# A change to a kernel

A Trainium2 kernel in Tile for eight cores. Each change is traced through the code before it is run; then its result is given, and at the end why.

## The inputs

From the reference program:

~~~python
kernel_name = 'mk_conv_preact_d2_conv_nchw64_d5a6e7'
~~~

The reference program's inputs, by name, type and shape, before any split over the cores:

~~~text
x: bfloat16 [8, 64, 256, 256]
L0_conv_w_LL: bfloat16 [64, 64]
L0_conv_b_LL: bfloat16 [64]
L0_conv_w_LH: bfloat16 [64, 64]
L0_conv_b_LH: bfloat16 [64]
L0_conv_w_HL: bfloat16 [64, 64]
L0_conv_b_HL: bfloat16 [64]
L0_conv_w_HH: bfloat16 [64, 64]
L0_conv_b_HH: bfloat16 [64]
L1_conv_weights1: bfloat16 [64, 64, 32, 32]
L1_conv_weights2: bfloat16 [64, 64, 32, 32]
~~~

## The kernel

This version passes the check below.

~~~python
import math
import ml_dtypes
import numpy as np
from concourse import bass, mybir
from concourse.libnrt import ArmIdentity
from concourse.kernels.custom_comms.operand import get_peer_info
_CORES = ("core_a", "core_b", "hbm")
_RANK_ARM = {a.logical: a for a in (ArmIdentity(k, n=128) for k in range(128))}
BF = mybir.dt.bfloat16
F32 = mybir.dt.float32
ALU = mybir.AluOpType
ACT = mybir.ActivationFunctionType
NB = 8
XR = 6
def input_shard_spec():
    return {
        "x": (None, None, _CORES, None),
        "L1_conv_weights1": (None, None, None, _CORES),
        "L1_conv_weights2": (None, None, None, _CORES),
    }
def _tables():
    n = np.arange(256)
    end = (n == 0) | (n == 255)
    eps_n = np.where(end, 1.0, 2.0)
    low = np.arange(32)
    kk = np.concatenate([low, 224 + low])
    eps_k = np.where((kk == 0) | (kk == 255), 1.0, 2.0)
    cos_l = np.cos(np.pi * n[:, None] * low[None, :] / 255.0)
    cos_k = np.cos(np.pi * n[:, None] * kk[None, :] / 255.0)
    dwf = eps_n[:, None] * cos_l
    dw = np.stack([dwf, dwf[n ^ 1]], 1).reshape(2, 128, 64).transpose(1, 0, 2)
    dh = (eps_n[:, None] * cos_k).reshape(128, 2, 64)
    ck = (cos_k * eps_k[None, :]).T.reshape(2, 2, 16, 128, 2).transpose(1, 0, 2, 4, 3)
    cl = (cos_l * np.where(low == 0, 1.0, 2.0)[None, :]).T
    bf = ml_dtypes.bfloat16
    sgn = np.array([1.0, -1.0])
    mix = np.zeros((2, 64, 2, 2, 2, 64), np.float32)
    bc = np.zeros((4, 2, 2), np.float32)
    for s2 in range(2):
        for a in range(2):
            for eh in range(2):
                for ew in range(2):
                    mix[s2, :, a, eh, ew, :] = 0.25 * sgn[s2 * eh] * sgn[a * ew] * np.eye(64)
                    bc[2 * a + s2, eh, ew] = 0.5 * sgn[s2 * eh] * sgn[a * ew]
    w1 = np.zeros((128, 774), np.float32)
    w1[:, 0:512] = mix.reshape(128, 512)
    w1[:, 512:640] = np.eye(128)
    w1[:4, 640:644] = bc.reshape(4, 4)
    w2 = np.zeros((128, 640), np.float32)
    w1[:, 646:774] = dw.reshape(128, 128)
    w2[:, 0:128] = dh.reshape(128, 128)
    w2[:64, 128:384] = ck.reshape(64, 256)
    w2[:32, 384:640] = cl
    f = np.zeros((128, 260), np.float32)
    p = np.arange(128)
    f[:, 0:128] = ((p[:, None] % 64) // 2 == (p[None, :] % 64) // 2)
    for q in range(128):
        if q % 32 < 16:
            f[q, 128 + q % 2] = 1.0 / 32.0
            f[q, 130 + q % 2] = 1.0 / (32.0 * 4096.0)
    same = (p[:, None] % 64) == (p[None, :] % 64)
    f[:, 132:260] = 255.0 * 255.0 * same * np.where((p[:, None] >= 64) & (p[None, :] >= 64), -1.0, 1.0)
    dc = np.zeros((8, 128, 2), np.float32)
    dc[0, :, 1] = 1.0
    dc[0, :64, 0] = 510.0 * 510.0
    return w1.astype(bf), w2.astype(bf), f, dc
def kernel(tc, ins, outs):
    nc = tc.nc
    out = outs[0]
    x = ins["x"]
    pid = nc.partition_id()
    t_w1, t_w2, t_f, t_dc = _tables()
    d_w1 = nc.inline_tensor(t_w1, name="tab_w1")
    d_w2 = nc.inline_tensor(t_w2, name="tab_w2")
    d_f = nc.inline_tensor(t_f, name="tab_f")
    d_dc = nc.inline_tensor(t_dc, name="tab_dc")
    with (
        tc.tile_pool(name="cst", bufs=1) as cst,
        tc.tile_pool(name="wk", bufs=2) as wk,
        tc.tile_pool(name="one", bufs=1) as one,
        tc.tile_pool(name="pb", bufs=2, space=bass.MemoryType.PSUM) as pb,
        tc.tile_pool(name="ps", bufs=2, space=bass.MemoryType.PSUM) as ps,
    ):
        w1t = cst.tile([128, 774], BF, name="w1t")
        w2t = cst.tile([128, 640], BF, name="w2t")
        fc = cst.tile([128, 260], F32, name="fc")
        dcm = cst.tile([128, 2], F32, name="dcm")
        wl1 = cst.tile([128, 64, 128], BF, name="wl1")
        wm = cst.tile([128, 2, 128], F32, name="wm")
        wsum = cst.tile([128, 128], F32, name="wsum")
        bconst = cst.tile([128, 2], F32, name="bconst")
        wn = cst.tile([128, 2, 64], BF, name="wn")
        eps_t = cst.tile([128, 1], F32, name="eps_t")
        b4 = cst.tile([4, 64], BF, name="b4")
        csrc = cst.tile([1, 64], BF, name="csrc")
        cdst = cst.tile([8, NB, 64], BF, name="cdst")
        xb = [cst.tile([128, 16, 256], BF, name=f"xb{i}") for i in range(XR)]
        slots_d = cst.tile([128, 3, 4096], BF, name="slots_d")
        slots_x = [cst.tile([128, 4, 4096], BF, name=f"slots_x{i}") for i in range(2)]
        sg = [cst.tile([16, 4, 128], F32, name=f"sg{i}") for i in range(2)]
        yr = [cst.tile([128, 4, 2, 64], BF, name=f"yr{i}") for i in range(4)]
        gall = [cst.tile([128, 16, 2, 64], BF, name=f"gall{i}") for i in range(3)]
        tz = [cst.tile([128, 64, 2, 2], BF, name=f"tz{i}") for i in range(2)]
        acc = [cst.tile([128, 2, 8], F32, name=f"acc{i}") for i in range(2)]
        mix = w1t[:, 0:512].rearrange("p (a e f) -> p a e f", a=2, e=2)
        idb = w1t[:, 512:640]
        bcf = w1t[0:4, 640:644].rearrange("p (h d) -> p h d", h=2)
        dw = w1t[:, 646:774].rearrange("p (c l) -> p c l", c=2)
        dh = w2t[:, 0:128].rearrange("p (d k) -> p d k", d=2)
        ck = w2t[0:64, 128:384].rearrange("p (d u) -> p d u", d=2)
        cl = w2t[:, 384:640]
        gm = fc[:, 0:128]
        wmode = wl1
        def load_x(b, n=1):
            t = xb[b % XR]
            s = 16 // n
            for j in range(n):
                for d in range(2):
                    nc.sync.dma_start(
                        out=t[64 * d : 64 * d + 64, s * j : s * j + s],
                        in_=x[b].rearrange("c (u d) w -> d c u w", d=2)[d][:, s * j : s * j + s],
                    )
        nc.gpsimd.memset(eps_t[:], 1e-5)
        warm = cst.tile([128, 1], F32, name="warm")
        nc.scalar.activation(out=warm[:], in_=eps_t[:], func=ACT.Sqrt)
        load_x(0, 2)
        for s, nm in enumerate("LL LH HL HH".split()):
            nc.gpsimd.dma_start(out=wn[64 * (s % 2) : 64 * (s % 2) + 64, s // 2], in_=ins["L0_conv_w_" + nm][:, :])
            nc.gpsimd.dma_start(out=b4[s : s + 1, :], in_=ins["L0_conv_b_" + nm][:].rearrange("(p o) -> p o", p=1))
        nc.gpsimd.dma_start(out=dcm[:], in_=d_dc[bass.ds(pid, 1), :, :].rearrange("r p o -> p (r o)"))
        nc.sync.dma_start(out=fc[:], in_=d_f[:, :])
        nc.sync.dma_start(out=w1t[:], in_=d_w1[:, :])
        load_x(1, 2)
        nc.sync.dma_start(out=w2t[:], in_=d_w2[:, :])
        def behind(ap):
            nc.sync.keepalive_nop([nc.sync.lower_ap(ap)])
        raw = [xb[XR - 2], xb[XR - 1]]
        prev = w2t[:]
        for o in range(2):
            for h, nm in enumerate(("L1_conv_weights1", "L1_conv_weights2")):
                behind(prev)
                prev = raw[o][64 * h : 64 * h + 64]
                nc.sync.dma_start(out=prev, in_=ins[nm][:, 32 * o : 32 * o + 32].rearrange("i o k l -> i o (k l)"))
        for b in range(2, XR - 2):
            for d in range(2):
                behind(prev)
                prev = xb[b][64 * d : 64 * d + 64]
                nc.sync.dma_start(out=prev, in_=x[b].rearrange("c (u d) w -> d c u w", d=2)[d])
        for i in range(2):
            nc.gpsimd.memset(tz[i][:], 0.0)
            nc.gpsimd.memset(acc[i][:], 0.0)
        nc.gpsimd.memset(csrc[:], 0.0)
        for i in range(3):
            nc.vector.memset(gall[i][:], 0.0)
        recv = [t[:] for t in (slots_d, *slots_x, *sg, *yr, *gall, cdst)]
        with (
            tc.collective(replica_groups=[list(range(8))], shared_outs=recv, sems=10 * NB) as cc,
            tc.manual_schedule(engines={mybir.EngineType.PE, mybir.EngineType.DVE, mybir.EngineType.Activation, mybir.EngineType.Pool, mybir.EngineType.SP}),
        ):
            e1, e2, ey, e3, ec, ls, pd0, pd1, px0, px1 = (cc.sems[i * NB : (i + 1) * NB] for i in range(10))
            flight = []
            spec, corr, xts, st6, st1, st2, aw, mrs, biases, pdct, fs, fts = ({} for _ in range(12))
            def stats_send(st, b, which, sem):
                pst = ps.tile([128, 512], F32, name="sm")
                nc.tensor.matmul(pst[0:2, 0:128], lhsT=st[:], rhs=gm, start=True, stop=True)
                so = wk.tile([2, 128], F32, name=f"so{which}")
                nc.vector.tensor_copy(out=so[:], in_=pst[0:2, 0:128])
                dst = sg[which][:, b % 4, :]
                n = cc.remote_dma_broadcast_einops(dst, so[:], remote_sem=sem, repeat="R p f -> S (R p) f")
                cc.wait_inc(sem, n, acquire=[dst])
            def busy(dst, n):
                for _ in range(n):
                    nc.tensor.matmul(dst, lhsT=idb, rhs=w1t[:, 0:512], start=True, stop=True)
            got = {}
            def stats_recv(*what):
                pst = ps.tile([128, 512], F32, name="sm")
                n = len(what)
                ms = wk.tile([128, n, 2], F32, name=f"ms{n}", bufs=3)
                r = wk.tile([128, n], F32, name=f"r{n}", bufs=3)
                for i, (b, which) in enumerate(what):
                    sel = fc[0:16, 128 + 2 * which : 130 + 2 * which]
                    nc.tensor.matmul(pst[:, 2 * i : 2 * i + 2], lhsT=sg[which][:, b % 4, :], rhs=sel, start=True, stop=True)
                    got[b, which] = (ms[:, i, 0:1], r[:, i : i + 1])
                nc.vector.tensor_copy(out=ms[:].rearrange("p n s -> p (n s)"), in_=pst[:, 0 : 2 * n])
                nc.vector.tensor_tensor(out=r[:], in0=ms[:, :, 0], in1=ms[:, :, 0], op=ALU.mult)
                nc.vector.tensor_tensor(out=r[:], in0=r[:], in1=ms[:, :, 1], op=ALU.min)
                nc.vector.tensor_tensor(out=r[:], in0=ms[:, :, 1], in1=r[:], op=ALU.subtract)
                nc.scalar.activation(out=r[:], in_=r[:], func=ACT.Sqrt, bias=eps_t[:], scale=1.0)
                def finish():
                    nc.vector.reciprocal(out=r[:], in_=r[:])
                return finish
            def T(b, i):
                t = xb[b % XR]
                uh, wc = divmod(i, 2)
                if i == 0:
                    spec[b] = wk.tile([128, 2, 4, 8, 16], BF, name="spec", bufs=3)
                xt = one.tile([128, 8, 128], BF, name="xt", bufs=4)
                xts[b, i] = xt
                pt = pb.tile([128, 8, 128], BF, name="pt")
                for u in range(8):
                    nc.tensor.transpose(pt[:, u], t[:, 8 * uh + u, 128 * wc : 128 * wc + 128], idb)
                if wc and b:
                    nc.vector.tensor_copy(out=xt[:], in_=pt[:])
                else:
                    nc.scalar.copy(out=xt[:], in_=pt[:])
            def D(b, uh):
                sp = spec[b]
                pd_ = ps.tile([128, 512], F32, name="sm")
                pv = pd_[:].rearrange("p (u f) -> p u f", u=8)
                for u in range(8):
                    for wc in range(2):
                        nc.tensor.matmul(pv[:, u], lhsT=xts[b, 2 * uh + wc][:, u, :], rhs=dw[:, wc], start=wc == 0, stop=wc == 1)
                for i in range(2):
                    nc.scalar.copy(
                        out=sp[:, i, :, :, 8 * uh : 8 * uh + 8],
                        in_=pd_[:].rearrange("p (u t s j) -> p t j s u", u=8, t=2, s=8)[:, i])
            def bn(b, n=1):
                if b >= NB:
                    return
                t = xb[b % XR]
                if b not in st6:
                    st6[b] = (wk.tile([128, 8, 6], F32, name="st6"), [])
                tile, seen = st6[b]
                for _ in range(n):
                    i = len(seen)
                    seen.append(i)
                    nc.vector.bn_stats(out=tile[:, i, :], in_=t[:, 2 * i : 2 * i + 2, :].rearrange("p u w -> p (u w)"))
            def aggr(b):
                if b >= NB:
                    return
                tile, seen = st6[b]
                assert len(seen) == 8
                st = st1[b] = wk.tile([128, 2], F32, name="st1")
                nc.vector.bn_aggr(out=st[:], in_=tile[:].rearrange("p a b -> p (a b)"))
                nc.vector.scalar_tensor_tensor(out=st[:, 1:2], in0=st[:, 0:1], scalar=st[:, 0:1], in1=st[:, 1:2], op0=ALU.mult, op1=ALU.add)
            def E1(b):
                if b < NB:
                    stats_send(st1[b], b, 0, e1[b])
            def prep_weights():
                pst = ps.tile([128, 512], F32, name="sm")
                pw = pst[:, 0:256].rearrange("p (e h o) -> p e h o", e=2, h=2)
                for dy in range(2):
                    for eh in range(2):
                        for a in range(2):
                            nc.tensor.matmul(pw[64 * dy : 64 * dy + 64, :, eh ^ dy, :], lhsT=wn[:, a, :], rhs=mix[:, a, eh, :], start=a == 0, stop=a == 1)
                for h in range(2):
                    nc.tensor.matmul(pst[64 * h : 64 * h + 64, 256:258], lhsT=b4[:], rhs=bcf[:, h, :], start=True, stop=True)
                nc.scalar.copy(out=wm[:].rearrange("p a b -> p (a b)"), in_=pst[:, 0:256])
                nc.scalar.copy(out=bconst[:], in_=pst[:, 256:258])
                nc.gpsimd.tensor_tensor(out=wsum[:], in0=wm[:, 0], in1=wm[:, 1], op=ALU.add)
            def scale(b):
                mean, r = got[b, 0]
                a = aw[b] = wk.tile([128, 2, 128], BF, name="a")
                nc.vector.tensor_scalar(out=a[:], in0=wm[:], scalar1=r, scalar2=None, op0=ALU.mult)
                mr = mrs[b] = wk.tile([128, 1], F32, name="mr")
                nc.vector.tensor_tensor(out=mr[:], in0=mean, in1=r, op=ALU.mult)
            def shift(b):
                pst = ps.tile([128, 512], F32, name="sm")
                nc.tensor.matmul(pst[:, 0:1], lhsT=wsum[:], rhs=mrs[b][:], start=True, stop=True)
                bias = biases[b] = wk.tile([128, 2], F32, name="bias")
                nc.vector.tensor_scalar(out=bias[:], in0=bconst[:], scalar1=pst[:, 0:1], scalar2=None, op0=ALU.subtract)
            def G(b, g):
                if b >= NB:
                    return
                a, bias, ac, t = aw[b], biases[b], acc[b % 2], xb[b % XR]
                xv = t[:, 4 * g : 4 * g + 4, :].rearrange("p u (v d) -> p d u v", d=2)
                bigs = [pb.tile([128, 512], F32, name="big", bufs=4) for _ in range(2)]
                for dx in range(2):
                    for k in range(2):
                        nc.tensor.matmul(bigs[dx][:], lhsT=a[:, dx ^ k, :], rhs=xv[:, k], start=k == 0, stop=(k == 1 and dx == 0))
                    if dx:
                        nc.tensor.matmul(bigs[dx][:], lhsT=idb, rhs=xv[:, dx], start=False, stop=True)
                for dx in range(2):
                    src = bigs[dx][:].rearrange("p (u v) -> p u v", u=4)
                    ao = ac[:, 0, 2 * g + dx : 2 * g + dx + 1]
                    if dx:
                        nc.scalar.activation(out=xv[:, dx], in_=src, func=ACT.Identity, bias=bias[:, dx : dx + 1], scale=1.0, accum_out=ao)
                    else:
                        nc.vector.scalar_tensor_tensor(out=xv[:, dx], in0=src, scalar=bias[:, dx : dx + 1], in1=xv[:, dx], op0=ALU.add, op1=ALU.add, accum_out=ao)
            def sq(b, g, dve=False):
                if b >= NB:
                    return
                t, ac = xb[b % XR], acc[b % 2]
                v = t[:, 4 * g : 4 * g + 4, :].rearrange("p u w -> p (u w)")
                if dve:
                    junk = one.tile([128, 1024], BF, name="xt", bufs=4)
                    nc.vector.scalar_tensor_tensor(out=junk[:], in0=v, scalar=1.0, in1=v, op0=ALU.mult, op1=ALU.mult, accum_out=ac[:, 1, g : g + 1])
                else:
                    junk = one.tile([128, 1024], BF, name="junk")
                    nc.scalar.activation(out=junk[:], in_=v, func=ACT.Square, accum_out=ac[:, 1, g : g + 1])
            def mixed(b):
                if b >= NB:
                    return
                a, sp = aw[b], spec[b]
                py = ps.tile([128, 512], F32, name="sm")
                for j in range(4):
                    o = py[:, 128 * j : 128 * j + 128]
                    z0, z1 = (sp[:, i, j].rearrange("p s u -> p (s u)") for i in range(2))
                    nc.tensor.matmul(o, lhsT=z0, rhs=a[:, 0, :], start=True, stop=False)
                    nc.tensor.matmul(o, lhsT=z1, rhs=a[:, 1, :], start=False, stop=False)
                    nc.tensor.matmul(o, lhsT=z0, rhs=idb, start=False, stop=True)
                ys = wk.tile([128, 512], BF, name="ys")
                nc.vector.tensor_copy(out=ys[:], in_=py[:])
                n = cc.remote_dma_broadcast_einops(
                    yr[b % 4][:].rearrange("p j d o -> p (j d o)"), ys[:], remote_sem=ey[b],
                    rearrange="R (S u) f -> S (R u) f", sizes={"S": 8, "u": 16})
                cc.wait_inc(ey[b], n, acquire=[yr[b % 4][:]])
            def fix(b):
                if b >= NB:
                    return
                pst = ps.tile([128, 512], F32, name="sm")
                for dx in range(2):
                    nc.tensor.matmul(pst[:, 0:1], lhsT=fc[:, 132:260], rhs=biases[b][:, dx : dx + 1], start=dx == 0, stop=dx == 1)
                corr[b] = wk.tile([128, 1], F32, name="corr", bufs=3)
                nc.vector.tensor_scalar(out=corr[b][:], in0=pst[:, 0:1], scalar1=dcm[:, 1:2], scalar2=None, op0=ALU.mult)
            def total(b):
                if b >= NB:
                    return
                st = st2[b] = wk.tile([128, 2], F32, name="st2")
                nc.vector.tensor_reduce(out=st[:], in_=acc[b % 2][:], op=ALU.add, axis=mybir.AxisListType.X)
            def E2(b):
                if b < NB:
                    stats_send(st2[b], b, 1, e2[b])
            def dct(b):
                y = yr[b % 4]
                pst = pdct[b] = ps.tile([128, 512], F32, name="sm")
                for l in range(4):
                    for h in range(2):
                        for d in range(2):
                            nc.tensor.matmul(
                                pst[64 * h : 64 * h + 64, 32 * l : 32 * l + 32],
                                lhsT=y[:, l, d, :], rhs=dh[:, d, 32 * h : 32 * h + 32],
                                start=d == 0, stop=d == 1)
            def norm(b):
                mean, r = got[b, 1]
                pst = pdct[b]
                md = wk.tile([128, 1], F32, name="md")
                nc.vector.scalar_tensor_tensor(out=md[:], in0=mean, scalar=dcm[:, 0:1], in1=corr[b][:], op0=ALU.mult, op1=ALU.subtract)
                z = tz[b % 2]
                zv = z[:].rearrange("p (k l) m h -> p k l m h", l=4)
                for h in range(2):
                    q = slice(64 * h, 64 * h + 64)
                    src = pst[q, 0:128].rearrange("p (l m k) -> p k l m", l=4, m=2)
                    nc.vector.tensor_scalar(out=zv[q, :, :, :, h], in0=src, scalar1=r[q], scalar2=None, op0=ALU.mult)
                for h, (m, mm, c) in enumerate(((0, 0, 0), (60, 1, 31))):
                    q = slice(64 * h, 64 * h + 64)
                    nc.vector.tensor_scalar(out=z[q, m, mm, h : h + 1], in0=pst[q, c : c + 1], scalar1=md[q], scalar2=r[q], op0=ALU.subtract, op1=ALU.mult)
            def modes(b, warm=2):
                z = tz[b % 2]
                pf = ps.tile([128, 512], F32, name="sm")
                busy(pf[:], warm)
                for m in range(64):
                    nc.tensor.matmul(pf[:, 4 * m : 4 * m + 4], lhsT=wmode[:, m, :], rhs=z[:, m].rearrange("p m h -> p (m h)"), start=True, stop=True)
                f = fs[b] = wk.tile([128, 4, 4, 16], BF, name="f")
                nc.vector.tensor_copy(out=f[:], in_=pf[:, 0:256].rearrange("p (k l j) -> p l j k", k=16, l=4))
            def turn(b):
                f = fs[b]
                ptt = pb.tile([128, 8, 128], BF, name="pt")
                for l in range(4):
                    nc.tensor.transpose(ptt[0:64, l, :], f[:, l].rearrange("p j k -> p (j k)"), idb)
                ft = fts[b] = wk.tile([64, 4, 64], BF, name="ft")
                tv = ptt[:, 0:4, :].rearrange("p l (o m) -> p m l o", m=2)
                nc.vector.tensor_copy(out=ft[0:32], in_=tv[0:32, 0])
                nc.scalar.copy(out=ft[32:64], in_=tv[32:64, 1])
            def rows(b, warm=0):
                ft = fts[b]
                pg = ps.tile([128, 512], F32, name="sm")
                busy(pg[:], warm)
                gs = wk.tile([128, 2, 4, 64], BF, name="gs")
                for d in range(2):
                    nc.tensor.matmul(pg[:, 256 * d : 256 * d + 256], lhsT=ck[:, d, :], rhs=ft[:].rearrange("p l o -> p (l o)"), start=True, stop=True)
                nc.scalar.copy(out=gs[:, 0].rearrange("p l o -> p (l o)"), in_=pg[:, 0:256])
                nc.vector.tensor_copy(out=gs[:, 1].rearrange("p l o -> p (l o)"), in_=pg[:, 256:512])
                ga = gall[b % 3]
                if b:
                    nc.gpsimd.keepalive_nop([nc.gpsimd.lower_ap(gall[(b - 1) % 3][0:32])])
                if b >= 2:
                    nc.gpsimd.clobber_nop([nc.gpsimd.lower_ap(gall[(b + 1) % 3][0:32])])
                n = 0
                for d in range(2):
                    n += cc.remote_dma_broadcast_einops(
                        ga[0:32, :, d, :], gs[:, d], remote_sem=e3[b],
                        rearrange="R (S u) l o -> S (R l) u o", sizes={"S": 8, "u": 16})
                cc.wait_inc(e3[b], n, acquire=[ga[0:32]])
            def s4(b, g):
                t = xb[b % XR]
                ga = gall[b % 3]
                for h in range(2):
                    big = pb.tile([128, 2, 256], F32, name="big", bufs=4)
                    for i in range(2):
                        u = 4 * g + 2 * h + i
                        if h:
                            nc.tensor.matmul(big[:, i, :], lhsT=idb, rhs=t[:, u, :], start=True, stop=False)
                        nc.tensor.matmul(big[:, i, :], lhsT=ga[:, u].rearrange("p d o -> p (d o)"), rhs=cl, start=h == 0, stop=True)
                    dst = t[:, 4 * g + 2 * h : 4 * g + 2 * h + 2, :]
                    if h:
                        nc.scalar.copy(out=dst, in_=big[:])
                    else:
                        nc.vector.tensor_tensor(out=dst, in0=big[:], in1=dst, op=ALU.add)
            def credit(b):
                nc.gpsimd.clobber_nop([nc.gpsimd.lower_ap(slots_d[:]), nc.gpsimd.lower_ap(slots_x[b % 2][:])])
                n = cc.remote_dma_broadcast_einops(cdst[:, b, :], csrc[:], remote_sem=ec[b], repeat="R p f -> S (R p) f")
                cc.wait_inc(ec[b], n, acquire=[cdst[:, b, :]])
                nc.gpsimd.clobber_nop([nc.gpsimd.lower_ap(cdst[:, b, :])])
            def write(b, src, r, u0, u1):
                us = 0.091 * (u1 - u0)
                for d in range(2):
                    ahead, k = 0.0, len(flight)
                    while k and ahead < 3.0:
                        k -= 1
                        ahead += flight[k][1]
                    if ahead >= 3.0 and k:
                        nc.sync.clobber_nop([nc.sync.lower_ap(flight[k - 1][0])])
                    dst = out[b].rearrange("o (r u d) w -> r d o u w", r=8, d=2)[r, d][:, u0:u1]
                    part = src[64 * d : 64 * d + 64]
                    flight.append((part, us))
                    nc.sync.dma_start(out=dst, in_=part, cond=pid == 0)
            def peer(base, r):
                return get_peer_info(_RANK_ARM[base + r].pa, _RANK_ARM[base].pa)
            def sent(b, r, base):
                cc.wait_inc(ls[b], 2 * peer(base, r).peer_dma_mask.bit_count(), acquire_for_writing=[xb[b % XR][:]], block_collective=True)
            def send(b, h):
                t = xb[b % XR]
                flat = t[:].rearrange("p u w -> p (u w)")
                sx = slots_x[b % 2]
                w = slice(2048 * h, 2048 * h + 2048)
                sd, px = (pd0, pd1)[h][b], (px0, px1)[h][b]
                for arm in tc.SwitchCoreId([mybir.EngineType.Pool], n=128):
                    r = arm.logical % 8
                    base = arm.logical - r
                    if r:
                        if h == 0 and b >= 2:
                            sent(b - 2, r, base)
                        p = peer(base, r)
                        dst, sem = (slots_d[:, r - 1, w], sd) if r < 4 else (sx[:, r - 4, w], px)
                        cc.remote_dma(dst, flat[:, w], remote_sem=sem, local_sem=ls[b], pid=p.peer_pid, routing_id=p.peer_routing_id, dma_engine_mask=p.peer_dma_mask)
                    else:
                        got = [sum(peer(base, q).peer_dma_mask.bit_count() for q in qs) for qs in (range(1, 4), range(4, 8))]
                        cc.wait_inc(sd, got[0], acquire=[slots_d[:, :, w]])
                        cc.wait_inc(px, got[1], acquire=[sx[:, :, w]])
            def writes(b):
                t = xb[b % XR]
                sx = slots_x[b % 2]
                def part(tile, i, h):
                    return tile[:, i, 2048 * h : 2048 * h + 2048].rearrange("p (u w) -> p u w", u=8)
                for h in range(2):
                    write(b, t[:, 8 * h : 8 * h + 8], 0, 8 * h, 8 * h + 8)
                for h in range(2):
                    for r in range(1, 4):
                        write(b, part(slots_d, r - 1, h), r, 8 * h, 8 * h + 8)
                    if b == 0:
                        for r in range(4, 8):
                            write(b, part(sx, r - 4, h), r, 8 * h, 8 * h + 8)
                if b:
                    for h in range(2):
                        for r in range(4, 8):
                            write(b, part(sx, r - 4, h), r, 8 * h, 8 * h + 8)
            def spread(eng, o, i0, i1):
                v = raw[o][:].rearrange("p u w -> p (u w)").rearrange("p (c q) -> p q c", q=64)
                for i in range(i0, i1):
                    dst, src = wl1[:, 8 * i : 8 * i + 8, 64 * o : 64 * o + 64], v[:, 8 * i : 8 * i + 8]
                    if eng is nc.scalar:
                        nc.scalar.copy(out=dst, in_=src)
                    else:
                        eng.tensor_copy(out=dst, in_=src)
            def tail(b):
                if 2 <= b and b - 2 + XR < NB:
                    load_x(b - 2 + XR)
                writes(b)
            def ready(b):
                if b < NB:
                    stats_recv((b, 0))()
                    scale(b)
            prep_weights()
            bn(0, 8)
            T(0, 0)
            T(0, 1)
            aggr(0)
            E1(0)
            T(0, 2)
            D(0, 0)
            T(0, 3)
            bn(1, 3)
            fin = stats_recv((0, 0))
            D(0, 1)
            fin()
            scale(0)
            spread(nc.gpsimd, 0, 0, 8)
            warmup = pb.tile([128, 512], F32, name="big", bufs=4)
            busy(warmup[:], 4)
            shift(0)
            G(0, 0)
            bn(1)
            sq(0, 0)
            G(0, 1)
            bn(1)
            G(0, 2)
            sq(0, 1, True)
            G(0, 3)
            sq(0, 2)
            sq(0, 3, True)
            total(0)
            E2(0)
            mixed(0)
            fix(0)
            spread(nc.scalar, 1, 0, 5)
            spread(nc.vector, 1, 5, 8)
            bn(1, 3)
            aggr(1)
            T(1, 0)
            dct(0)
            E1(1)
            fin = stats_recv((0, 1))
            T(1, 1)
            fin()
            norm(0)
            for b in range(XR - 2, XR):
                load_x(b)
            modes(0, 3)
            T(1, 2)
            bn(2)
            turn(0)
            D(1, 0)
            fin = stats_recv((1, 0))
            rows(0)
            fin()
            scale(1)
            shift(1)
            G(1, 0)
            sq(1, 0)
            T(1, 3)
            bn(2)
            s4(0, 0)
            s4(0, 1)
            send(0, 0)
            s4(0, 2)
            s4(0, 3)
            send(0, 1)
            tail(0)
            D(1, 1)
            G(1, 1)
            sq(1, 1)
            T(2, 0)
            mixed(1)
            G(1, 2)
            bn(2, 2)
            T(2, 1)
            G(1, 3)
            sq(1, 2)
            bn(2, 4)
            aggr(2)
            D(2, 0)
            sq(1, 3)
            fix(1)
            total(1)
            E2(1)
            T(2, 2)
            E1(2)
            T(2, 3)
            bn(3, 4)
            D(2, 1)
            ready(2)
            shift(2)
            for b in range(1, NB):
                n, m = b + 1, b + 2
                p = m < NB
                G(n, 0)
                fin = stats_recv((b, 1))
                dct(b)
                bn(m)
                G(n, 1)
                fin()
                norm(b)
                sq(n, 0)
                p and T(m, 0)
                bn(m)
                modes(b)
                p and T(m, 1)
                bn(m)
                turn(b)
                G(n, 2)
                rows(b)
                sq(n, 1)
                p and D(m, 0)
                mixed(n)
                bn(m)
                G(n, 3)
                p and aggr(m)
                p and T(m, 2)
                sq(n, 2)
                p and E1(m)
                fix(n)
                bn(m + 1)
                sq(n, 3)
                s4(b, 0)
                p and T(m, 3)
                total(n)
                bn(m + 1)
                s4(b, 1)
                E2(n)
                credit(b)
                send(b, 0)
                bn(m + 1)
                s4(b, 2)
                p and D(m, 1)
                s4(b, 3)
                send(b, 1)
                tail(b)
                bn(m + 1)
                p and ready(m)
                p and shift(m)
            for arm in tc.SwitchCoreId([mybir.EngineType.Pool], n=128):
                r = arm.logical % 8
                if r:
                    for b in range(NB - 2, NB):
                        sent(b, r, arm.logical - r)
~~~

## The check

Each version is built for the chip and then run in the instruction-level simulator with its race detector on. The run must end, and the outputs must be finite and agree with the reference within bounds. A version can fail by a data race, a semaphore race, a deadlock, NaN or inf, wrong values, a read of memory that it has not written, or a refusal by the build. The simulator fills memory that was never written with NaN and refuses most reads of bytes that still belong to an earlier tile. Tile gives a tile its slot at its first write; tiles of one tag take their slots in the order in which the code first writes them, while other ready work may be reordered; a deadlock over slots is found when the kernel is built. The race detector takes semaphore waits and drains, with what follows from them, as order. Queue order serves between TensorE's matmuls and transposes, except in the row-tile case below; on another engine it does not order a compute instruction's write after an earlier compute instruction's read, whatever the distance. It also counts as data races, when nothing orders them, two engines on one PSUM bank and 32-partition quadrant, reads included; two matmuls from different row tiles of one tiling mode into one bank and quadrant; and two Pool instructions in which different Q7 cores both read or both write the same 16 partitions, the cores being counted from each operand's start partition. A wait on an engine's compute instruction covers its earlier compute instructions. Most reads of SBUF or PSUM bytes last written under another tensor's name are refused, padding included.

## Change 1, to the kernel above

~~~diff
--- before.py
+++ after.py
@@ -141,7 +141,7 @@
                 behind(prev)
                 prev = raw[o][64 * h : 64 * h + 64]
                 nc.sync.dma_start(out=prev, in_=ins[nm][:, 32 * o : 32 * o + 32].rearrange("i o k l -> i o (k l)"))
-        for b in range(2, XR - 2):
+        for b in range(2, 3):
             for d in range(2):
                 behind(prev)
                 prev = xb[b][64 * d : 64 * d + 64]
@@ -159,7 +159,7 @@
         ):
             e1, e2, ey, e3, ec, ls, pd0, pd1, px0, px1 = (cc.sems[i * NB : (i + 1) * NB] for i in range(10))
             flight = []
-            spec, corr, xts, st6, st1, st2, aw, mrs, biases, pdct, fs, fts = ({} for _ in range(12))
+            spec, corr, xts, st6, st1, st2, aw, mrs, biases, pdct, fs, fts, grp, tps, fin = ({} for _ in range(15))
             def stats_send(st, b, which, sem):
                 pst = ps.tile([128, 512], F32, name="sm")
                 nc.tensor.matmul(pst[0:2, 0:128], lhsT=st[:], rhs=gm, start=True, stop=True)
@@ -190,20 +190,28 @@
                     nc.vector.reciprocal(out=r[:], in_=r[:])
                 return finish
             def T(b, i):
+                if b >= NB:
+                    return
                 t = xb[b % XR]
                 uh, wc = divmod(i, 2)
                 if i == 0:
                     spec[b] = wk.tile([128, 2, 4, 8, 16], BF, name="spec", bufs=3)
                 xt = one.tile([128, 8, 128], BF, name="xt", bufs=4)
                 xts[b, i] = xt
-                pt = pb.tile([128, 8, 128], BF, name="pt")
+                pt = tps[b, i] = pb.tile([128, 8, 128], BF, name="pt")
                 for u in range(8):
                     nc.tensor.transpose(pt[:, u], t[:, 8 * uh + u, 128 * wc : 128 * wc + 128], idb)
-                if wc and b:
+            def Tc(b, i):
+                if b >= NB:
+                    return
+                xt, pt = xts[b, i], tps.pop((b, i))
+                if i % 2 and b:
                     nc.vector.tensor_copy(out=xt[:], in_=pt[:])
                 else:
                     nc.scalar.copy(out=xt[:], in_=pt[:])
             def D(b, uh):
+                if b >= NB:
+                    return
                 sp = spec[b]
                 pd_ = ps.tile([128, 512], F32, name="sm")
                 pv = pd_[:].rearrange("p (u f) -> p u f", u=8)
@@ -255,6 +263,8 @@
                 mr = mrs[b] = wk.tile([128, 1], F32, name="mr")
                 nc.vector.tensor_tensor(out=mr[:], in0=mean, in1=r, op=ALU.mult)
             def shift(b):
+                if b >= NB:
+                    return
                 pst = ps.tile([128, 512], F32, name="sm")
                 nc.tensor.matmul(pst[:, 0:1], lhsT=wsum[:], rhs=mrs[b][:], start=True, stop=True)
                 bias = biases[b] = wk.tile([128, 2], F32, name="bias")
@@ -262,14 +272,20 @@
             def G(b, g):
                 if b >= NB:
                     return
-                a, bias, ac, t = aw[b], biases[b], acc[b % 2], xb[b % XR]
+                a, t = aw[b], xb[b % XR]
                 xv = t[:, 4 * g : 4 * g + 4, :].rearrange("p u (v d) -> p d u v", d=2)
-                bigs = [pb.tile([128, 512], F32, name="big", bufs=4) for _ in range(2)]
+                bigs = grp[b, g] = [pb.tile([128, 512], F32, name="big", bufs=4) for _ in range(2)]
                 for dx in range(2):
                     for k in range(2):
                         nc.tensor.matmul(bigs[dx][:], lhsT=a[:, dx ^ k, :], rhs=xv[:, k], start=k == 0, stop=(k == 1 and dx == 0))
                     if dx:
                         nc.tensor.matmul(bigs[dx][:], lhsT=idb, rhs=xv[:, dx], start=False, stop=True)
+            def Ge(b, g):
+                if b >= NB:
+                    return
+                bias, ac, t = biases[b], acc[b % 2], xb[b % XR]
+                xv = t[:, 4 * g : 4 * g + 4, :].rearrange("p u (v d) -> p d u v", d=2)
+                bigs = grp.pop((b, g))
                 for dx in range(2):
                     src = bigs[dx][:].rearrange("p (u v) -> p u v", u=4)
                     ao = ac[:, 0, 2 * g + dx : 2 * g + dx + 1]
@@ -467,68 +483,80 @@
                 if 2 <= b and b - 2 + XR < NB:
                     load_x(b - 2 + XR)
                 writes(b)
-            def ready(b):
+            def ask(b, which):
                 if b < NB:
-                    stats_recv((b, 0))()
-                    scale(b)
+                    fin[b, which] = stats_recv((b, which))
+            def know(b, which):
+                if b < NB:
+                    fin[b, which]()
+                    if which:
+                        norm(b)
+                    else:
+                        scale(b)
             prep_weights()
             bn(0, 8)
             T(0, 0)
+            Tc(0, 0)
             T(0, 1)
+            Tc(0, 1)
             aggr(0)
             E1(0)
             T(0, 2)
+            Tc(0, 2)
             D(0, 0)
             T(0, 3)
+            Tc(0, 3)
             bn(1, 3)
-            fin = stats_recv((0, 0))
+            ask(0, 0)
             D(0, 1)
-            fin()
-            scale(0)
+            know(0, 0)
             spread(nc.gpsimd, 0, 0, 8)
             warmup = pb.tile([128, 512], F32, name="big", bufs=4)
             busy(warmup[:], 4)
             shift(0)
-            G(0, 0)
-            bn(1)
-            sq(0, 0)
-            G(0, 1)
-            bn(1)
-            G(0, 2)
-            sq(0, 1, True)
-            G(0, 3)
-            sq(0, 2)
-            sq(0, 3, True)
+            for g in range(4):
+                G(0, g)
+                Ge(0, g)
+                sq(0, g, g == 3)
+                if g < 3:
+                    bn(1)
             total(0)
             E2(0)
             mixed(0)
+            behind(yr[0][:])
+            load_x(3)
             fix(0)
-            spread(nc.scalar, 1, 0, 5)
-            spread(nc.vector, 1, 5, 8)
-            bn(1, 3)
+            T(1, 0)
+            spread(nc.vector, 1, 0, 6)
+            Tc(1, 0)
+            spread(nc.scalar, 1, 6, 8)
+            bn(1, 2)
             aggr(1)
-            T(1, 0)
+            T(1, 1)
+            ask(0, 1)
             dct(0)
+            know(0, 1)
             E1(1)
-            fin = stats_recv((0, 1))
-            T(1, 1)
-            fin()
-            norm(0)
-            for b in range(XR - 2, XR):
-                load_x(b)
-            modes(0, 3)
-            T(1, 2)
-            bn(2)
+            behind(sg[0][:, 1, :])
+            load_x(4)
+            modes(0, 5)
+            Tc(1, 1)
             turn(0)
             D(1, 0)
-            fin = stats_recv((1, 0))
+            bn(2)
+            T(1, 2)
+            Tc(1, 2)
+            ask(1, 0)
             rows(0)
-            fin()
-            scale(1)
+            know(1, 0)
+            behind(gall[0][0:32])
+            load_x(5)
             shift(1)
+            T(1, 3)
+            Tc(1, 3)
             G(1, 0)
+            Ge(1, 0)
             sq(1, 0)
-            T(1, 3)
             bn(2)
             s4(0, 0)
             s4(0, 1)
@@ -537,78 +565,141 @@
             s4(0, 3)
             send(0, 1)
             tail(0)
+            G(1, 1)
             D(1, 1)
-            G(1, 1)
+            Ge(1, 1)
+            bn(2)
+            G(1, 2)
+            mixed(1)
             sq(1, 1)
-            T(2, 0)
-            mixed(1)
-            G(1, 2)
-            bn(2, 2)
-            T(2, 1)
+            Ge(1, 2)
+            bn(2)
             G(1, 3)
             sq(1, 2)
-            bn(2, 4)
+            Ge(1, 3)
+            bn(2, 2)
+            sq(1, 3)
+            T(2, 0)
+            Tc(2, 0)
+            total(1)
+            bn(2, 2)
+            E2(1)
             aggr(2)
+            fix(1)
+            E1(2)
+            T(2, 1)
+            Tc(2, 1)
+            bn(3, 2)
             D(2, 0)
-            sq(1, 3)
-            fix(1)
-            total(1)
-            E2(1)
+            ask(1, 1)
+            dct(1)
+            know(1, 1)
+            ask(2, 0)
+            modes(1)
             T(2, 2)
-            E1(2)
+            know(2, 0)
+            turn(1)
+            Tc(2, 2)
+            shift(2)
+            G(2, 0)
+            Ge(2, 0)
+            rows(1)
+            sq(2, 0)
             T(2, 3)
-            bn(3, 4)
+            Tc(2, 3)
+            bn(3, 2)
+            G(2, 1)
+            Ge(2, 1)
+            sq(2, 1)
             D(2, 1)
-            ready(2)
-            shift(2)
-            for b in range(1, NB):
+            for g in range(4):
+                s4(1, g)
+                if g == 1:
+                    credit(1)
+                    send(1, 0)
+            send(1, 1)
+            tail(1)
+            mixed(2)
+            G(2, 2)
+            Ge(2, 2)
+            bn(3, 2)
+            sq(2, 2)
+            G(2, 3)
+            Ge(2, 3)
+            bn(3, 2)
+            sq(2, 3)
+            aggr(3)
+            E1(3)
+            total(2)
+            T(3, 0)
+            Tc(3, 0)
+            E2(2)
+            T(3, 1)
+            Tc(3, 1)
+            fix(2)
+            bn(4, 4)
+            D(3, 0)
+            T(3, 2)
+            Tc(3, 2)
+            ask(3, 0)
+            T(3, 3)
+            know(3, 0)
+            Tc(3, 3)
+            D(3, 1)
+            shift(3)
+            for b in range(2, NB):
                 n, m = b + 1, b + 2
-                p = m < NB
                 G(n, 0)
-                fin = stats_recv((b, 1))
+                ask(b, 1)
                 dct(b)
+                Ge(n, 0)
                 bn(m)
                 G(n, 1)
-                fin()
-                norm(b)
+                know(b, 1)
+                T(m, 0)
+                Tc(m, 0)
+                Ge(n, 1)
+                modes(b)
                 sq(n, 0)
-                p and T(m, 0)
-                bn(m)
-                modes(b)
-                p and T(m, 1)
-                bn(m)
+                T(m, 1)
                 turn(b)
+                Tc(m, 1)
                 G(n, 2)
                 rows(b)
+                Ge(n, 2)
                 sq(n, 1)
-                p and D(m, 0)
+                bn(m, 2)
+                D(m, 0)
                 mixed(n)
+                G(n, 3)
                 bn(m)
-                G(n, 3)
-                p and aggr(m)
-                p and T(m, 2)
+                aggr(m)
+                Ge(n, 3)
                 sq(n, 2)
-                p and E1(m)
+                T(m, 2)
+                E1(m)
+                sq(n, 3)
+                Tc(m, 2)
+                s4(b, 0)
                 fix(n)
                 bn(m + 1)
-                sq(n, 3)
-                s4(b, 0)
-                p and T(m, 3)
+                T(m, 3)
                 total(n)
-                bn(m + 1)
+                Tc(m, 3)
                 s4(b, 1)
                 E2(n)
                 credit(b)
                 send(b, 0)
+                ask(m, 0)
                 bn(m + 1)
                 s4(b, 2)
-                p and D(m, 1)
+                know(m, 0)
+                D(m, 1)
                 s4(b, 3)
+                shift(m)
+                bn(m + 1, 2)
                 send(b, 1)
                 tail(b)
-                bn(m + 1)
-                p and ready(m)
-                p and shift(m)
             for arm in tc.SwitchCoreId([mybir.EngineType.Pool], n=128):
                 r = arm.logical % 8
                 if r:
~~~

### Trace

**Step 1. Hunks in order.**
- Prologue loads: `range(2, 3)`; xb[3] is no longer preloaded.
- New dicts `grp, tps, fin`.
- `T` keeps the eight transposes into tag `pt`; new `Tc` evacuates into `xt`. `T`, `D` and `shift` gain guards.
- `G` keeps the matmuls into two `big` tiles; new `Ge` does the evacuation and accum outputs.
- `ready` becomes `ask` (stats_recv) and `know` (finish, then norm or scale).
- Batch 0 and 1 prologue reordered; `behind(yr[0][:])`, `behind(sg[0][:, 1, :])` and `behind(gall[0][0:32])` gate load_x(3), (4), (5) on SP; the spread split changes to vector 0–6, scalar 6–8.
- Batch 1's iteration is unrolled, and the loop starts at b=2 with a new order. No tile shape or pool size changes.

**Step 2. bn counts against `assert len(seen) == 8`.** Batch 1: 3, three in the g loop, then 2, total 8, then aggr(1). Batch 2: 1+1+1+1+2+2 = 8 before aggr(2). Batch 3: 2+2+2+2 = 8 before aggr(3). Batch 4: `bn(4, 4)`, then in trip b=2 `bn(m)`, `bn(m, 2)`, `bn(m)`: 8. Each trip gives batch m+1 1+1+2 = 4, so batches 5, 6 and 7 also reach 4+4. Every aggr follows its eighth call, and at most one st6 is open when the next begins.

**Step 3. Are the original x values still there for T and bn?** Ge(b,g) overwrites rows 4g..4g+3. The only T placed after a Ge of its own batch is T(2,3), after Ge(2,0). It reads `8 * uh + u` with uh=1, rows 8–15, while Ge(2,0) wrote rows 0–3; Ge(2,2) comes later. T(1,3) precedes G(1,0), and T(3,3) precedes the loop's G(3,0). In the loop all T(m,·) precede G(m,0) of the next trip.

**Step 4. Does splitting G change values?** The matmuls of group g read that group's rows, and both dx writes stay in Ge, after all five matmuls. `grp.pop((b, g))` finds its key since every Ge follows its G. The guards for b=8 return in both. sq(b,g) follows Ge(b,g) in every place, and total(1), total(2) and total(n) follow the fourth sq and Ge.

**Step 5. Slots of `big` (4).** The widest overlap would be two G groups without an evacuation between them. In the trip: G(n,0), Ge(n,0), G(n,1), Ge(n,1), G(n,2), Ge(n,2), G(n,3), Ge(n,3). In the prologue G(1,1) is open across D(1,1) only, and G(1,2) across mixed(1) and sq(1,1). At most two tiles await evacuation in issue order when a new pair is asked for, so s4's pairs find slots too.

**Step 6. Slots of `pt` (2) and `xt` (4).** Trip: T(m,0)/Tc, then T(m,1) takes the second slot, turn(b) takes the first, and its own copies come before Tc(m,1). T(m,2) waits only on copies already listed. Prologue cases: T(1,1) then turn(0) then Tc(1,1); T(2,2) then turn(1) then Tc(2,2); both hold two. For `xt`, the first write is in Tc; D(b,0) retires two and D(b,1) the others. The DVE junk of `sq(0, 3, True)` comes after D(0,1), so a slot is free.

**Step 7. Slots of `sm` (2).** dct(b) holds one until norm. Between dct(0) and `know(0, 1)` no sm is taken; E1(1) now stands after it. The same holds for dct(1). In the trip between dct(b) and know(b,1) stand Ge, bn and G, none using sm. ask(0,1)'s tile is freed by its DVE copy, which is ahead of norm on DVE. ask(2,0) takes the slot beside modes(1), and is evacuated before the modes copy in DVE order.

**Step 8. Other two- and three-deep tags.** `a`: scale(2) comes after mixed(1) and G(1,3); scale(3) after mixed(2) and G(2,3); scale(m) after mixed(n). `bias`: shift(m) follows fix(n), so only n and m live. `corr` (3): fix(0), fix(1), fix(2) each precede their norm. `ms1`, `r1` (3): no more than two asks stand open. `spec` (3): D(m,0) while n awaits mixed(n), two live. mixed(1), (2) and (3) follow D(·,1) of their batch.

**Step 9. Load ring and weight table.** xb[3] is written by load_x(3) before `bn(3, 2)`. xb[4] is raw[0], read by the Pool spread; xb[5] is raw[1], read by vector 0–6 and scalar 6–8, together all 64 modes. load_x(4) and load_x(5) are traced after these readers, so the tracked write-after-read waits hold them. The first readers are bn(4,4) and bn(5) in trip 2. modes(0) follows all spreads. load_x(6) still stands in tail(2), before bn(6) in trip 3.

**Step 10. Can the SP gates hang?** behind(yr[0]) needs mixed(0) of all cores, which needs E1(0), weights and xb[0], all loaded earlier on SP. behind(sg[0][:,1]) needs E1(1), that is xb[1]. behind(gall[0]) needs rows(0), which needs the raw loads but not xb[3..5]. On each engine rows(0) precedes any consumer of the gated loads: the first is bn(3), far later. tail(0)'s writes come after the gates and nothing before rows(0) waits on them. No cycle.

**Step 11. Do the SP reads race with later remote writes?** yr[0] is rewritten by mixed(4) in trip 3. Each core's nop precedes its load_x(3), which feeds bn(3) and E1(3); every core awaits E1(3) in ask(3,0) first. sg[0][:,1] is rewritten by E1(5); the nop precedes load_x(4), bn(4), E1(4), awaited by ask(4,0) in trip 2. gall[0] is rewritten by rows(3); here the load_x(5) chain gives E1(5) only after rows(3), so it does not serve. Instead rows(2) runs `clobber_nop` on gall[(2+1)%3] = gall[0], which covers local readers including the SP nop, and rows(3)'s keepalive on gall[2] awaits rows(2) from all cores. Closed by that pair. How wait_inc is lowered for another reader engine is not printed, though gall already has readers on Pool and PE.

**Step 12. Pool order for batch 1.** credit(1), send(1,0), send(1,1) now precede E2(2) and E1(3). credit(1) awaits each core's clobber of slots_d, hence core 0's writes(0), already traced in tail(0) and independent of E2(2). send(1,0) follows s4(1,0) and s4(1,1), which cover rows 0–7, its 2048 elements. Sends still run 0, 1, 2 in order, so ls and the pd/px counts stand. E1(3) is sent before ask(3,0).

**Step 13. Weighing.** No fault was met: counts reach 8, slots close in issue order, and values are unchanged. The riskiest new access is the SP read of gall[0], closed by `nc.gpsimd.clobber_nop([nc.gpsimd.lower_ap(gall[(b + 1) % 3][0:32])])`. The remaining doubt is the unprinted lowering of the SP gates. The forecast is a pass.

Verdict before the run: it passes the check (chance of passing: 86 in 100).

### Result

The version passed the check.

## Why change 1 passed

A near version read memory that it had not written, or went out of bounds:

~~~text
concourse.bass_interp.WorkerFailure: Worker process crashed during simulation: 1 (exit code 1), 2 (exit code 1), 3 (exit code 1), 4 (exit code 1), 5 (exit code 1), 6 (exit code 1), 7 (exit code 1), 8 (exit code 1)
Worker 1 raised RuntimeError: Attempt to read data for sbuf tensor spec_1857 (id: 118) accessed memory that's potentially conflicting with
- spec_222 (line 198, id: 43)
(The other workers' errors are in this exception's `raised`, and on stderr.)
~~~

From that version to this one:

~~~diff
--- before.py
+++ after.py
@@ -640,6 +640,11 @@
             bn(4, 4)
             D(3, 0)
+            T(3, 2)
+            Tc(3, 2)
             ask(3, 0)
+            T(3, 3)
             know(3, 0)
+            Tc(3, 3)
+            D(3, 1)
             shift(3)
             for b in range(2, NB):
~~~

The easiest break is batch 3 at the hand-over from the unrolled code to the loop. `mixed(n)` in trip b=2 has n=3 and reads all of spec[3] as `sp[:, i, j].rearrange("p s u -> p (s u)")`, u 0 to 15. `D(b, uh)` fills only `8 * uh : 8 * uh + 8`. The loop's transposes and D use m = b + 2, which begins at 4, so nothing in it can supply batch 3. What keeps it right is `D(3, 1)` before the loop, fed by `T(3, 2)`, `Tc(3, 2)`, `T(3, 3)` and `Tc(3, 3)`.

The near version lacks exactly these lines. There u 8 to 15 of spec[3] is never written under its own name. With `bufs=3` the fourth spec tile takes a slot used before, and by its low number spec_222 in the message looks like batch 0's tile. That fits the refusal of a read of spec_1857 that conflicts with spec_222. The reader is `mixed(3)`: only `mixed` reads spec, and every other batch gets both of its D calls. The deciding rule, that most reads of bytes last written under another tensor's name are refused, is the checker's, and the message shows such a refusal; the missing half follows from the code.

On a chip. No chip run of this version is shown, and a pass in the simulator leaves that open.

The trace in hindsight. Step 8 decided it: "mixed(1), (2) and (3) follow D(·,1) of their batch" is the very order the near version lacks for batch 3, though the trace gave it only a clause and ranked a read of gall[0] as riskier. Step 6 is wrong in one prologue case: the code runs `T(1, 1)`, then `Tc(1, 1)`, then `turn(0)`, so turn(0) does not stand between them and only one `pt` tile is open there; the conclusion on slots is unharmed. Step 10 says that all the weights come on SP, but `wn` and `b4` are loaded by `nc.gpsimd.dma_start`; no SP gate stands before those loads, so its conclusion holds too. Recounted: eight bn_stats for each of batches 0 to 7, and the tags named in Steps 5 to 8 do not overfill in issue order. Steps 11 and 13 left the lowering of the SP gates open; the pass settles that no race or hang was reported for them in the simulator.

To carry over. When loop trips are peeled off a software pipeline, list for the first remaining trip each tile it reads and find every producer call, both halves included, in the peeled code. A producer indexed b + 2 in the loop never serves batch b + 1 of the first trip.
